# A change to a kernel

A Trainium2 kernel in Tile. Each change is traced through the code before it is run; then its result is given, and at the end why.

## The inputs

From the reference program:

~~~python
kernel_name = 'mk_sandwich_d1_jaxref_r4_2d3a0d'
~~~

The reference program's inputs, by name, type and shape:

~~~text
L0_attn_x: float32 [4, 1024, 512]
L0_attn_Wq: float32 [512, 512]
L0_attn_Wv: float32 [512, 512]
L0_attn_Wo: float32 [512, 512]
L0_attn_Wg: float32 [512, 512]
L0_attn_ln_gamma: float32 [512]
L0_attn_ln_beta: float32 [512]
L0_attn_beta: float32 [16]
L0_ffn_gate_w: float32 [512, 1536]
L0_ffn_up_w: float32 [512, 1536]
L0_ffn_down_w: float32 [1536, 512]
L0_ffn_gate_scale: float32 [1536]
L0_ffn_up_scale: float32 [1536]
L0_ffn_down_scale: float32 [512]
~~~

## The kernel

This version passes the check below. Parts that the changes do not touch are left out, as marked.

~~~python
import math
from contextlib import ExitStack
import concourse.bass as bass
import concourse.tile as tile
from concourse import mybir
from concourse.bass import ds, ts
from concourse.masks import make_identity
from concourse._compat import with_exitstack
F32 = mybir.dt.float32
I32 = mybir.dt.int32
F32R = mybir.dt.float32r
F8 = mybir.dt.float8e4
AF = mybir.ActivationFunctionType
ALU = mybir.AluOpType
P = 128
EPS = 1e-5
TINY = 2.0**-126
@with_exitstack
def retention_ffn_sandwich(
    ctx: ExitStack,
    tc: tile.TileContext,
    x: bass.AP,
# ... lines 23 to 37 left out
):
    nc = tc.nc
    NT, D = x.shape
    I = gate_w.shape[1]
    NC = D // P
    NI = I // P
    TB = 512
    NS = TB // P
    NB = NT // TB
    Q = 32
    NQ = P // Q
    const = ctx.enter_context(tc.tile_pool(name="const", bufs=1))
    wpool = ctx.enter_context(tc.tile_pool(name="weights", bufs=1))
    xpool = ctx.enter_context(tc.tile_pool(name="x", bufs=2 * NS))
    big = ctx.enter_context(tc.tile_pool(name="big", bufs=1))
    work = ctx.enter_context(tc.tile_pool(name="work", bufs=2))
    small = ctx.enter_context(tc.tile_pool(name="small", bufs=3))
    dram = ctx.enter_context(tc.tile_pool(name="dram", bufs=2 * NS, space=bass.MemoryType.DRAM))
    ps_a = ctx.enter_context(tc.tile_pool(name="ps_a", bufs=1, space=bass.MemoryType.PSUM))
    ps_f = ctx.enter_context(tc.tile_pool(name="ps_f", bufs=2, space=bass.MemoryType.PSUM))
    ps_d = ctx.enter_context(tc.tile_pool(name="ps_d", bufs=1, space=bass.MemoryType.PSUM))
    class InOrder:
        def __init__(self, engine):
            self.engine = engine
        def __getattr__(self, name):
            op = getattr(self.engine, name)
            return lambda *args, **kwargs: tc.keep_in_program_order(op(*args, **kwargs))
    pe, dve, act, pool, sp = (
        InOrder(e) for e in (nc.tensor, nc.vector, nc.scalar, nc.gpsimd, nc.sync)
    )
    def load_x(t, s, queues):
        xt = xpool.tile([P, D], F32, tag="x", name=f"x_{t}_{s}")
        w = D // len(queues)
        for h, queue in enumerate(queues):
            queue.dma_start(xt[:, ts(h, w)], x[ds(t * TB + s * P, P), ts(h, w)])
        return xt
    x_first = [load_x(0, s, [sp, act]) for s in range(NS)]
    def load_const(src, cols, name, queue=None):
        t = const.tile([P, cols], F32, tag=name, name=name)
        (queue or sp).dma_start(t, src)
        return t
    def load_square(src, name):
        w = wpool.tile([P, NC, D], F32, tag=name, name=name)
        v = src.rearrange("(c p) f -> p c f", p=P)
        for h in range(2):
            sp.dma_start(w[:, 2 * h : 2 * h + 2, :], v[:, 2 * h : 2 * h + 2, :])
        return w
    beta_sb = load_const(beta, NC, "beta_sb", act)
    wv_sb = load_square(wvT, "wv_sb")
    wq_sb = load_square(wqT, "wq_sb")
    gate_sb = wpool.tile([P, NC, I], F32R, tag="gate_sb", name="gate_sb")
    up_sb = wpool.tile([P, NC, I], F32R, tag="up_sb", name="up_sb")
    down_sb = wpool.tile([P, NI, D], F32R, tag="down_sb", name="down_sb")
# ... lines 91 to 93 left out
    PW = 2 * NC * P
# ... lines 95 to 101 left out
    ident = const.tile([P, P], F32, tag="ident", name="ident")
    make_identity(nc, ident)
    mean_r = const.tile([P, P], F32R, tag="mean_r", name="mean_r")
    mean_w = mean_r.bitcast(F32)
    dve.memset(mean_w, 1.0 / D)
    eps_sb = const.tile([P, 1], F32, tag="eps_sb", name="eps_sb")
    dve.memset(eps_sb, EPS)
    neg_low = const.tile([P, 1], F32, tag="neg_low", name="neg_low")
    dve.memset(neg_low, -(2.0**-6))
    low_unit = const.tile([P, 1], F32, tag="low_unit", name="low_unit")
    dve.memset(low_unit, 1.5 * 2.0**14)
    neg_max = const.tile([P, 1], F32, tag="neg_max", name="neg_max")
    dve.memset(neg_max, -448.0)
    nhalf = const.tile([P, NS], F32, tag="nhalf", name="nhalf")
    dve.memset(nhalf, -0.5)
    carry = const.tile([P, NC], F32, tag="carry", name="carry")
    NF = 2 * NI
    over = const.tile([P, NF], F32, tag="over", name="over")
    total = const.tile([P, 1], F32, tag="total", name="total")
    lam = const.tile([P, NC], F32, tag="lam", name="lam")
    act.activation(lam[:, 0:1], eps_sb, AF.Exp)
    def decay():
        act.activation(lam, beta_sb, AF.Exp, scale=-math.log(2.0))
        dve.tensor_scalar(lam, lam, -1.0, 1.0, ALU.mult, ALU.add)
        dve.tensor_scalar(lam, lam, TINY, 1.0, ALU.max, ALU.min)
    def scratch(n):
        t = big.tile([P, 4, PW], F32, tag="x1n", name=f"scr_{n}", bufs=2)
        return [t[:, j, :] for j in range(4)]
    s0, s1 = scratch(0), scratch(1)
    s2 = work.tile([P, PW], F32, tag="xn", name="scr_2", bufs=1)
    NFIRST = 8
    parts = s0 + s1 + [s2]
# ... lines 134 to 139 left out
    def as_dst(z, n):
        return z.rearrange("p (a b) -> p a b", a=pieces[n][0].shape[1])
    def load_piece(n):
        sp.dma_start(as_dst(parts[places[n][0]], n), pieces[n][1])
    def round_weights():
        def unit(n):
            w, c = (parts[k] for k in places[n])
            dve.tensor_scalar(c.bitcast(I32), w.bitcast(I32), 0x7F800000, None, ALU.bitwise_and)
            open_units.append((n, c))
        def finish(n):
            w, c = (parts[k] for k in places[n])
            if any(m == n for m, _ in open_units):
                units()
            dve.tensor_tensor(w, w, c, ALU.add)
            yield
            dve.tensor_tensor(pieces[n][0], as_dst(w, n), as_dst(c, n), ALU.subtract)
            for m in range(n + 1, len(pieces)):
                if freed_by[m] == n:
                    load_piece(m)
            yield
# ... lines 160 to 167 left out
    rounding = round_weights()
    def units():
        while open_units:
            _, c = open_units.pop(0)
            act.activation(c, c, AF.Relu, bias=neg_low)
            act.activation(c, c, AF.Identity, scale=1.5 * 2.0**20, bias=low_unit)
    def rounds(n, now=True):
        for _ in range(n):
            next(rounding, None)
            if now:
                units()
    def find_over():
        k = 0
        for j in range(4):
            for w in (gate_sb, up_sb, down_sb):
                v = w[:, ts(j, NI // 4), :] if w is down_sb else w[:, :, ts(j, I // 4)]
                for sign in (1.0, -1.0):
                    tag = "ret" if k >= 18 else "xn"
                    seen = work.tile(list(v.shape), F8, tag=tag, name=f"seen_{k}", bufs=2 if k >= 18 else 1)
# ... lines 187 to 193 left out
    def pass_over():
        dve.reduce_sum(total, over, mybir.AxisListType.X)
        yield
        po = ps_tile("over_all", "pa0")
        pe.matmul(po[:, :1], mean_w, total, start=True, stop=True)
        yield
        dve.tensor_scalar(total, po[:, :1], 3e38, 3e38, ALU.mult, ALU.mult)
        dve.tensor_scalar(total, total, 0.0, None, ALU.mult)
        dve.tensor_scalar(ds_sb, ds_sb, total, None, ALU.add)
        yield
    passing = pass_over()
    def stats(src, mv):
        st = small.tile([P, 6], F32, tag="st", name="st")
        dve.bn_stats(st, src)
        dve.bn_aggr(mv, st)
    def rstd_in_place(var, n):
        pool.tensor_scalar(var, var, EPS, 1.0, ALU.add, ALU.mult)
        pool.tensor_tensor(var, var, nhalf[:, :n], ALU.pow)
    def moments(src):
        mv = small.tile([P, 2], F32, tag="mv", name="mv")
        stats(src, mv)
        rstd_in_place(mv[:, 1:2], 1)
        return mv
    def center_scale(dst, src, mv):
        dve.tensor_scalar(dst, src, mv[:, 0:1], mv[:, 1:2], ALU.subtract, ALU.mult)
    def shift_scale(dst, src, mv):
        nb = small.tile([P, 1], F32, tag="nb", name="nb", bufs=1)
        act.activation(nb, mv[:, 0:1], AF.Identity, scale=-1.0)
        act.activation(nb, nb, AF.Identity, scale=mv[:, 1:2])
        act.activation(dst, src, AF.Identity, bias=nb, scale=mv[:, 1:2])
    def project(po, w, col, parts, tokens=slice(None)):
        out = po.rearrange("p (g j) -> p g j", j=Q) if len(parts[0].shape) == 4 else po
        for c in range(NC):
            for h, part in enumerate(parts):
                pe.matmul(
                    out[:, tokens], w[:, c, ts(col, P)], part[:, c, tokens],
                    start=(c == 0 and h == 0), stop=(c == NC - 1 and h == len(parts) - 1),
                )
    homes = {"pa0": ps_a, "pa1": ps_a, "pf": ps_f, "pd0": ps_d, "pd1": ps_d, "pd2": ps_d, "pd3": ps_d}
    pa_turn = [1]
    def ps_tile(name, home="pa"):
        if home == "pa":
            pa_turn[0] = 1 - pa_turn[0]
            home = f"pa{pa_turn[0]}"
        elif home[:2] == "pa":
            pa_turn[0] = int(home[2])
        return homes[home].tile([P, TB], F32, tag=home, name=name)
    def turn(src, name, home="pa"):
        pt = ps_tile(name, home).rearrange("p (c j) -> p c j", c=NC)
        for c in range(NC):
            pe.transpose(pt[:, c, :], src[:, ts(c, P)], ident)
        return pt
    def turn_by_blocks(dst, src, tag, name):
        t = work.tile([P, NQ, NC, Q], F32, tag=tag, name=name)
        dve.transpose(t, src.rearrange("p (c a i) -> p a c i", c=NC, a=NQ))
        m = dram.tile([P, NQ, NC, Q], F32, tag="turn", name=f"m{name}", bufs=3)
        for b in range(NQ):
            sp.dma_start(
                m[:, b].rearrange("(a i) c j -> i a (c j)", a=NQ),
                t[ts(b, Q)].rearrange("i a c j -> i a (c j)"),
            )
        return lambda: sp.dma_start(dst, m)
    FAST = 2
    H = TB // 2
    order = [("v", j) for j in (1, 2, 6, 7, 4, 5, 3)]
# ... lines 259 to 264 left out
    }
    squares = {"v": (wvT, wv_sb), "q": (wqT, wq_sb)}
    operands = {}
    def weight_sums():
        for k, (src, w) in squares.items():
            v = src.rearrange("(c p) f -> p c f", p=P)
            a11, a12, a21, a22 = (w[:, i : i + 2, o : o + H] for o in (0, H) for i in (0, 2))
            operands[k] = {1: v[:, 0:2, 0:H], 2: v[:, 2:4, 0:H], 4: v[:, 2:4, H:D]}
            made[k] = {5: a22, 7: a21, 6: a11, 3: a12}
            dve.tensor_tensor(a22, a21, a22, ALU.add)
            yield
            dve.tensor_tensor(a21, a11, a21, ALU.subtract)
            yield
            dve.tensor_tensor(a11, a22, a11, ALU.subtract)
            yield
            dve.tensor_tensor(a12, a12, a11, ALU.subtract)
            yield
    made = {}
    adding = weight_sums()
    def output_sums():
        v = woT.rearrange("(c p) f -> p c f", p=P)
        b11, b12, b21, b22 = (wo_sb[:, i : i + 2, o : o + H] for i in (0, 2) for o in (0, H))
        operands["o"] = {1: v[:, 0:2, 0:H], 2: v[:, 2:4, 0:H], 3: v[:, 2:4, H:D]}
        made["o"] = {5: b11, 7: b12, 6: b22, 4: b21}
        dve.tensor_tensor(b11, b12, b11, ALU.subtract)
        dve.tensor_tensor(b12, b22, b12, ALU.subtract)
        dve.tensor_tensor(b22, b22, b11, ALU.subtract)
        dve.tensor_tensor(b21, b21, b22, ALU.subtract)
    def keep_sums(k):
        for j, t in made[k].items():
            operands[k][j] = dram.tile([P, 2, H], F32, tag=f"sum_{k}{j}", name=f"dsum_{k}{j}", bufs=1)
            sp.dma_start(operands[k][j], t)
    RING = 4
    total_products = len(order) * (NB - FAST)
    fetched = [0]
    def fetch_weights():
        n = fetched[0]
        if n < total_products:
            k, j = order[n % len(order)]
            sp.dma_start(w_ring[:, n % RING], operands[k][j])
            fetched[0] += 1
    class Retention:
        def __init__(self, t, xt=None):
            self.t = t
            self.xt = xt or [load_x(t, s, [sp]) for s in range(NS)]
            self.mv = small.tile([P, NS, 2], F32, tag="mv4", name=f"mv4_{t}", bufs=2)
            self.pv, self.pq, self.pg, self.ret, self.g = {}, {}, {}, {}, {}
            self.po, self.mvo, self.x1n, self.ptx, self.kept = {}, {}, {}, {}, {}
            self.center = shift_scale if t < 2 else center_scale
            self.fast = t >= FAST
            self.made = 0
        def stats(self, s):
            stats(self.xt[s], self.mv[:, s, :])
        def rstd(self, s=None):
            if s is None:
                rstd_in_place(self.mv[:, :, 1], NS)
            else:
                rstd_in_place(self.mv[:, s, 1:2], 1)
        def new_xnT(self):
            self.xnT = big.tile([P, TB // Q, NC, Q], F32, tag="xnT", name=f"xnT_{self.t}")
            self.by_chunk = self.xnT.rearrange("p g c j -> p c g j")
        def shift(self):
            mean, rstd = self.mv[:, :, 0], self.mv[:, :, 1]
            pool.tensor_scalar(mean, mean, -1.0, 1.0, ALU.mult, ALU.mult)
            pool.tensor_tensor(mean, mean, rstd, ALU.mult)
        def norm_x(self, s, shifted=False):
            if self.t < 3:
                xn = work.tile([P, D], F32, tag="tok", name=f"xn_{self.t}_{s}", bufs=4)
            else:
                self.pair = work.tile([P, 2, D], F32, tag="xn", name=f"xn_{self.t}_{s}", bufs=1)
                xn = self.pair[:, 0, :]
            if shifted:
                mean, rstd = self.mv[:, s, 0:1], self.mv[:, s, 1:2]
                act.activation(xn, self.xt[s], AF.Identity, bias=mean, scale=rstd)
            else:
                center_scale(xn, self.xt[s], self.mv[:, s, :])
            self.x1n[s] = xn
        def turn_x(self, s, home="pa"):
            self.ptx[s] = turn(self.x1n.pop(s), f"ptx_{self.t}_{s}", home)
        def keep_x(self, s, copy=act.copy):
            copy(self.by_chunk[:, :, ts(s, NQ)], self.ptx.pop(s).rearrange("p c (b j) -> p c b j", j=Q))
        def send_x(self, s):
            if s == 0:
                self.m = dram.tile([TB, D], F32, tag="turn_x", name=f"mx_{self.t}", bufs=2)
            if self.t < 3:
                sq = work.tile([P, D], F32, tag="ret", name=f"xs_{self.t}_{s}")
            else:
                sq = self.pair[:, 1, :]
            dve.transpose(
                sq.rearrange("p (a c j) -> p a c j", a=NQ, c=NC),
                self.x1n.pop(s).rearrange("p (c a i) -> p a c i", c=NC, a=NQ),
            )
            sp.dma_start(self.m[ts(s, P), :], sq)
        def fetch_x(self):
            for a in range(NQ):
                sp.dma_start(
                    self.xnT[ts(a, Q)].rearrange("p g c j -> p g (c j)"),
                    self.m[:, ts(a, P)].rearrange("(g i) f -> i g f", i=Q),
                )
        def input_sums(self, *which, engine=pool):
            x = self.by_chunk
            b11, b12, b21, b22 = (
                x[:, i : i + 2, g : g + TB // Q // 2, :] for i in (0, 2) for g in (0, TB // Q // 2)
            )
            ts_ = [t_sums[:, k].rearrange("p c (g j) -> p c g j", j=Q) for k in range(4)]
            self.right = {1: b11, 2: b21, 3: b22, 5: ts_[0], 6: ts_[1], 7: ts_[2], 4: ts_[3]}
            ops = {1: (ts_[0], b12, b11), 2: (ts_[1], b22, ts_[0]), 3: (ts_[2], b22, b12), 4: (ts_[3], b21, ts_[1])}
            for k in which:
                dst, x, y = ops[k]
                engine.tensor_tensor(dst, x, y, ALU.subtract)
        def products(self, n=1):
            for _ in range(n):
                self.product()
        def product(self):
            k, j = order[self.made]
            n = (self.t - FAST) * len(order) + self.made
            self.made += 1
            w = w_ring[:, n % RING]
            if j in (1, 6, 5):
                bank = ps_tile(f"p{k}{j}_{self.t}", f"pa{banks[k][j]}").rearrange("p (c f) -> p c f", c=2)
                if j == 6:
                    self.bank_b = bank
                else:
                    self.bank_a = bank
            bank = self.bank_b if j in (6, 7, 4) else self.bank_a
            for o in range(2):
                out_ = bank[:, o]
                if k != "o" and len(self.right[j].shape) == 4:
                    out_ = out_.rearrange("p (g j) -> p g j", j=Q)
                for c in range(2):
                    if k == "o":
                        left, right = self.left[j][:, c, ts(o, P)], w[:, c, :]
                    else:
                        left, right = w[:, c, ts(o, P)], self.right[j][:, c]
                    pe.matmul(
                        out_, left, right,
                        start=(j in (1, 6, 5) and o == 0 and c == 0), stop=True,
                        skip_group_check=True,
                    )
            fetch_weights()
            if k == "o":
                return self.add_o(j, bank)
            c12, p1, s167 = (mids[:, m] for m in (1, 2, 3))
            if k == "v" and self.t == FAST:
                if j == 1:
                    self.p1 = work.tile([P, 2, H], F32, tag="rstd", name="p1", bufs=1)
                p1 = self.p1
            if j == 1:
                act.copy(p1, bank)
            elif j == 6:
                dve.tensor_tensor(c12, bank, p1, ALU.add)
            elif j == 7:
                dve.tensor_tensor(s167, bank, p1, ALU.add)
            elif j == 2:
                self.take(k, 0, 0, bank)
            elif j == 4:
                dve.tensor_tensor(p1, bank, p1, ALU.add)
                self.take(k, 1, 0, p1)
            elif j == 5:
                dve.tensor_tensor(s167, bank, s167, ALU.add)
                self.take(k, 1, 1, s167)
            else:
                dve.tensor_tensor(c12, bank, c12, ALU.add)
                self.take(k, 0, 1, c12)
        def y_sums(self, *which):
            y = self.y
            a11, a12, a21, a22 = (y[:, c : c + 2, ts(h, H)] for h in range(2) for c in (0, 2))
            s1, s2, s3, s4 = (t_sums[:, k] for k in range(4))
            self.left = {1: a11, 2: a12, 3: s4, 4: a22, 5: s1, 6: s2, 7: s3}
            ops = {
                1: (dve, s1, a21, a22, ALU.add), 2: (dve, s2, s1, a11, ALU.subtract),
                3: (pool, s3, a11, a21, ALU.subtract), 4: (pool, s4, a12, s2, ALU.subtract),
            }
            for k in which:
                engine, dst, x, y, op = ops[k]
                engine.tensor_tensor(dst, x, y, op)
        def add_o(self, j, bank):
            by_tile = mids.rearrange("p (r s) h f -> p r s h f", r=2)
            c11, c12, c21, c22 = (by_tile[:, r, :, h, :] for r in range(2) for h in range(2))
# ... lines 444 to 460 left out
        def take(self, k, o, h, src):
            if k == "v":
                if o == h == 0:
                    self.y = big.tile([P, NC, TB], F32, tag="y", name=f"y_{self.t}")
# ... lines 465 to 476 left out
            elif k == "q":
                y = self.y[:, ts(o, 2), ts(h, H)]
                dve.tensor_tensor(y, src, y, ALU.mult)
                if o == h == 0:
                    self.sum = work.tile([P, TB], F32, tag="rstd", name=f"ysum_{self.t}", bufs=1)
# ... lines 482 to 487 left out
            else:
                act.activation(mids[:, 2 * o + h], src, AF.Silu)
        def v(self, c, home="pa", tokens=slice(None)):
            if c not in self.pv:
                self.pv[c] = ps_tile(f"pv_{self.t}_{c}", home)
            project(self.pv[c], wv_sb, c, [self.by_chunk], tokens)
        def scan(self, c):
            home = big if self.t == 1 and c > 1 else work
            tag, bufs = ("fuse", 3) if home is big else ("ret", 2)
            self.ret[c] = ret = home.tile([P, TB], F32, tag=tag, name=f"ret_{self.t}_{c}", bufs=bufs)
# ... lines 498 to 506 left out
            dve.tensor_copy(carry[:, c : c + 1], ret[:, TB - 1 : TB])
        def q(self, c, home="pa", tokens=slice(None)):
            if c not in self.pq:
                self.pq[c] = ps_tile(f"pq_{self.t}_{c}", home)
            project(self.pq[c], wq_sb, c, [self.by_chunk], tokens)
        def y_of(self, c):
            if c == 0:
                self.y = big.tile([P, NC, TB], F32, tag="y", name=f"y_{self.t}")
                self.sum = work.tile([P, TB], F32, tag="rstd", name=f"ysum_{self.t}", bufs=1)
            y = self.y
            dve.tensor_tensor(y[:, c, :], self.pq.pop(c), self.ret.pop(c), ALU.mult)
            if c == 1:
                pool.tensor_tensor(self.sum, y[:, 0, :], y[:, 1, :], ALU.add)
            elif c > 1:
                pool.tensor_tensor(self.sum, self.sum, y[:, c, :], ALU.add)
        def halves(self):
            self.hi, self.lo = (
                work.tile([P, TB], F32R, tag="ret", name=f"half_{self.t}") for _ in range(2)
            )
            act.copy(self.hi, self.sum)
            dve.tensor_tensor(self.lo, self.sum, self.hi, ALU.subtract)
        def average(self, dst):
            if self.t == 0:
                pe.matmul(dst, mean_w, self.sum, start=True, stop=True)
            else:
                pe.matmul(dst, mean_r, self.hi, start=True, stop=False)
                pe.matmul(dst, mean_r, self.lo, start=False, stop=True)
        def mean(self):
            self.mu = ps_tile(f"mu_{self.t}", "pa1" if self.fast else "pa")
            self.average(self.mu)
        def center_y(self):
            y = self.y
            self.sum = work.tile([P, TB], F32, tag="rstd", name=f"sqsum_{self.t}", bufs=1)
            for c in range(NC):
                dve.tensor_tensor(y[:, c, :], y[:, c, :], self.mu, ALU.subtract)
                if c == 0:
                    act.activation(self.sum, y[:, 0, :], AF.Square)
                else:
                    sq = work.tile([P, TB], F32, tag="ret", name=f"sq_{self.t}_{c}")
                    act.activation(sq, y[:, c, :], AF.Square)
                    pool.tensor_tensor(self.sum, self.sum, sq, ALU.add)
        def var(self):
            var = ps_tile(f"var_{self.t}", "pa1" if self.fast else "pa")
            self.average(var)
            self.sum = work.tile([P, TB], F32, tag="rstd", name=f"rstd_{self.t}", bufs=1)
            act.activation(self.sum, var, AF.Sqrt, bias=eps_sb)
        def rstd_y(self):
            dve.reciprocal(self.sum, self.sum)
        def gate(self, c, home="pa"):
            self.pg[c] = ps_tile(f"pg_{self.t}_{c}", home)
            project(self.pg[c], wg_sb, c, [self.by_chunk])
        def silu(self, c):
            home = big if self.t == 0 and c == 3 else work
            tag, bufs = ("fuse", 3) if home is big else ("tok", 4) if self.t == 1 and c == 0 else ("sg", 3)
            self.g[c] = home.tile([P, TB], F32, tag=tag, name=f"g_{self.t}_{c}", bufs=bufs)
            act.activation(self.g[c], self.pg.pop(c), AF.Silu)
        def g_of(self, c, home="pa"):
            self.gate(c, home)
            self.silu(c)
        def scale_y(self, c):
            y = self.y
            dve.scalar_tensor_tensor(
                y[:, c, :], y[:, c, :], gamma_sb[:, c : c + 1], self.sum, ALU.mult, ALU.mult
            )
        def gate_y(self, c):
            y = self.y[:, c, :]
            if self.fast:
                y = y.rearrange("p (h f) -> p h f", h=2)
                g = mids[:, 2 * (c // 2) : 2 * (c // 2) + 2, c % 2, :]
            else:
                g = self.g.pop(c)
            dve.scalar_tensor_tensor(y, y, lnb_sb[:, c : c + 1], g, ALU.add, ALU.mult)
        def z(self, c):
            self.scale_y(c)
            self.gate_y(c)
        def o(self, s, home="pa"):
            self.po[s] = ps_tile(f"po_{self.t}_{s}", home)
            for c in range(NC):
                pe.matmul(
                    self.po[s], self.y[:, c, ts(s, P)], wo_sb[:, c, :],
                    start=(c == 0), stop=(c == NC - 1),
                )
        def o_moments(self, s):
            self.mvo[s] = moments(self.po[s])
        def x1_of(self, s):
            self.x1n[s] = work.tile([P, D], F32, tag="tok", name=f"x1n_{self.t}_{s}", bufs=4)
            center = shift_scale if self.fast else self.center
            center(self.x1n[s], self.po.pop(s), self.mvo[s])
            pool.tensor_tensor(self.xt[s], self.xt[s], self.x1n[s], ALU.add)
            self.kept[s] = dram.tile([P, D], F32, tag="kept", name=f"kept_{self.t}_{s}")
            sp.dma_start(self.kept[s], self.xt[s])
        def x1_moments(self, s):
            self.mvo[s] = moments(self.xt[s])
        def x1n_of(self, s, center=None):
            (center or self.center)(self.x1n[s], self.xt[s], self.mvo.pop(s))
        def new_x1nT(self):
            self.x1nT = big.tile(
                [P, 2, NC, TB], F32R, tag="x1n", name=f"x1nT_{self.t}", bufs=2
            )
            self.pt = {}
        def turn_x1n(self, s, home="pa"):
            self.pt[s] = turn(self.x1n.pop(s), f"pt1_{self.t}_{s}", home)
        def move_x1n(self, s):
            x1n = self.x1n.pop(s)
            dst = x1n.rearrange("p (b c j) -> p b c j", b=NQ, c=NC)
            self.pt[s] = dst.rearrange("p b c j -> p c b j")
            return turn_by_blocks(dst, x1n, "ret", f"xs1_{self.t}_{s}")
        def part(self, h, s):
            part = self.x1nT[:, h, :, ts(s, P)]
            if len(self.pt[s].shape) == 4:
                part = part.rearrange("p c (b j) -> p c b j", j=Q)
            return part
        def upper_of(self, s):
            act.copy(self.part(0, s), self.pt[s])
        def rest_of(self, s):
            dve.tensor_tensor(self.part(1, s), self.pt[s], self.part(0, s), ALU.subtract)
            self.pt.pop(s)
    class Ffn:
        def __init__(self, a):
            self.t, self.kept = a.t, a.kept
            self.parts = [a.x1nT[:, 0], a.x1nT[:, 1]]
            self.f, self.g = {}, {}
            self.last = self.t == NB - 1
            self.lag = 4 if self.last else 2
            if self.last:
                self.more = [
                    big.tile([P, 2, 2, TB], F32R, tag=tag, name=f"more_{tag}") for tag in ("xnT", "y")
                ]
        def gate(self, i):
            pg = ps_f.tile([P, TB], F32, tag="pf", name=f"pfg_{self.t}_{i}")
            project(pg, gate_sb, i, self.parts)
            self.g[i] = work.tile([P, TB], F32, tag="sg", name=f"gate_{self.t}_{i}", bufs=3)
            act.activation(self.g[i], pg, AF.Silu, scale=gs_sb[:, i : i + 1])
        def up(self, i):
            self.pu = ps_f.tile([P, TB], F32, tag="pf", name=f"pfu_{self.t}_{i}")
            project(self.pu, up_sb, i, self.parts)
        def fuse(self, i):
            g = self.g[i]
            dve.scalar_tensor_tensor(g, self.pu, us_sb[:, i : i + 1], g, ALU.mult, ALU.mult)
            k = i % 7
            if self.last and k > 2:
                f = self.more[(k - 3) // 2][:, (k - 3) % 2, :, :]
            else:
                f = big.tile([P, 2, TB], F32R, tag="fuse", name=f"fuse_{self.t}_{i}", bufs=3)
            act.copy(f[:, 0, :], g)
            self.f[i] = f
        def rest(self, i):
            f = self.f[i]
            dve.tensor_tensor(f[:, 1, :], self.g.pop(i), f[:, 0, :], ALU.subtract)
        def sums(self):
            self.pds = [ps_tile(f"pd_{self.t}_{s}", f"pd{s}") for s in range(NS)]
        def down(self, i, tokens=None):
            f = self.f[i]
            for s in range(NS) if tokens is None else tokens:
                for h in range(2):
                    pe.matmul(
                        self.pds[s], f[:, h, ts(s, P)], down_sb[:, i, :],
                        start=(i == 0 and h == 0), stop=(i == NI - 1 and h == 1),
                    )
        def fetch(self):
            self.x1 = []
            for s in range(NS):
                x1 = xpool.tile([P, D], F32, tag="x", name=f"x1_{self.t}_{s}")
                sp.dma_start(x1, self.kept[s])
                self.x1.append(x1)
            self.d = [None] * NS
            self.mv = small.tile([P, NS, 2], F32, tag="mv4", name=f"mvd_{self.t}", bufs=2)
        def scale(self, s):
            self.d[s] = work.tile([P, D], F32, tag="tok", name=f"d_{self.t}_{s}", bufs=4)
            dve.tensor_tensor(self.d[s], self.pds[s], ds_sb, ALU.mult)
        def stats(self, s):
            stats(self.d[s], self.mv[:, s, :])
        def rstd(self, s=None):
            if s is None:
                rstd_in_place(self.mv[:, :, 1], NS)
            else:
                rstd_in_place(self.mv[:, s, 1:2], 1)
        def shift(self):
            mean, rstd = self.mv[:, :, 0], self.mv[:, :, 1]
            pool.tensor_scalar(mean, mean, -1.0, 1.0, ALU.mult, ALU.mult)
            pool.tensor_tensor(mean, mean, rstd, ALU.mult)
        def norm_shifted(self, s):
            mean, rstd = self.mv[:, s, 0:1], self.mv[:, s, 1:2]
            act.activation(self.d[s], self.d[s], AF.Identity, bias=mean, scale=rstd)
        def root(self, s):
            var = self.mv[:, s, 1:2]
            act.activation(var, var, AF.Sqrt, bias=eps_sb)
        def inverse(self, s):
            var = self.mv[:, s, 1:2]
            dve.reciprocal(var, var)
        def norm(self, s, center=center_scale):
            center(self.d[s], self.d[s], self.mv[:, s, :])
        def add(self, s, engine=pool):
            if engine is dve and s == NS - 1:
                return self.add_halves(s)
            engine.tensor_tensor(self.d[s], self.d[s], self.x1[s], ALU.add)
            if self.t == 0:
                late[s] = dram.tile([P, D], F32, tag="late", name=f"late_{s}", bufs=NS)
                sp.dma_start(late[s], self.d[s])
            else:
                self.store(s)
        def add_halves(self, s):
            for h, queue in enumerate((sp, act)):
                cols = ts(h, D // 2)
                dve.tensor_tensor(self.d[s][:, cols], self.d[s][:, cols], self.x1[s][:, cols], ALU.add)
                queue.dma_start(out[ds(self.t * TB + s * P, P), cols], self.d[s][:, cols])
        def store(self, s):
            sp.dma_start(out[ds(self.t * TB + s * P, P), :], self.d[s])
    late = {}
    def fetch_late():
        for s in range(NS):
            d = work.tile([P, D], F32, tag="tok", name=f"late_{s}", bufs=4)
            sp.dma_start(d, late[s])
            late[s] = d
    def store_late():
        for s in range(NS):
            act.activation(late[s], late[s], AF.Identity, bias=total)
            sp.dma_start(out[ds(s * P, P), :], late[s])
    def warm(n):
        for _ in range(n):
            pe.matmul(idle, mean_w, mean_w, start=True, stop=True)
    idle = ps_d.tile([P, P], F32, tag="pd0", name="idle")
# ... lines 729 to 759 left out
    wo_sb = load_square(woT, "wo_sb")
# ... lines 761 to 867 left out
    for t in range(NB):
        f, n = Ffn(a), None
        fast = b is not None and b.fast
        for i in range(NI):
# ... lines 872 to 907 left out
            if t == 0 and i in (5, 6):
                n.norm_x(2 * i - 10, True)
                n.norm_x(2 * i - 9, True)
            for _ in range(look[i][0] if t == 1 else 0):
                next(search)
            if fast and i < 10:
                b.product()
            if t == 2 and i == 0:
                next(passing)
            if fast and i == 2:
                l.stats(0)
# ... lines 919 to 962 left out
            if fast and i == 9:
                b.x1_moments(0)
                b.x1_moments(1)
            if fast and i == 10:
                b.x1_of(2)
                b.x1_of(3)
            units()
            f.up(i)
            if n and i == 11:
                n.input_sums()
                n.product()
            f.fuse(i)
            if t == 0 and i == 10:
                load = b.move_x1n(2)
# ... lines 977 to 982 left out
                b.x1n_of(3, center_scale)
            if fast and i == 11:
                f.rest(10)
            if n and i == 11:
                n.input_sums(*((3, 4) if fast else (1, 2)))
            if t == 0 and i == 11:
                b.upper_of(2)
            if fast and i == 9:
# ... lines 991 to 994 left out
                for load in loads:
                    load()
                if n:
                    n.input_sums(1, 2)
            if fast and i == 11:
                for s in range(2):
                    b.upper_of(s)
# ... lines 1002 to 1004 left out
            if t == 2 and i == 0:
                next(passing)
            if fast and i < 6:
                b.products(2 if i == 1 else 1)
            if fast and i == 2:
                l.stats(1)
            if fast and i == 3:
# ... lines 1012 to 1042 left out
            if fast and i == 10:
                b.x1_moments(2)
                b.x1_moments(3)
                b.x1n_of(2)
            if t == 0:
                if i == 3:
                    rounds(2, now=False)
# ... lines 1050 to 1080 left out
            if n and t == 0 and i == 7:
                n.fetch_x()
            if t == 0 and i == 9:
                w_ring = wpool.tile([P, RING, 2, H], F32, tag="wv_sb", name="w_ring")
                for _ in range(RING // 2):
                    fetch_weights()
            if t == 0 and i in (8, 9):
                keep_sums("vq"[i - 8])
# ... lines 1089 to 1102 left out
            if n and i == 11:
# ... lines 1104 to 1111 left out
                b.rest_of(3)
                if t == 0:
                    n.input_sums(3, engine=dve)
            if fast and (i < 3 or i in (7, 8)):
                b.product()
            if fast and i == 2:
                l.stats(2)
            if fast and i == 3:
                b.mean()
                b.center_y()
            if fast and i == 4:
                b.product()
                b.var()
                b.rstd_y()
            if n and i == 11:
                n.products(2 if t else 1)
                if t == 0:
                    n.input_sums(4, engine=dve)
                    f.rest(11)
            if n and t > 0 and i == 5:
                n.stats(0)
                n.stats(1)
            if t == 1 and i == 0:
                output_sums()
                keep_sums("o")
            if t == 0 and i == 10:
                t_sums = wpool.tile([P, 4, 2, H], F32, tag="wq_sb", name="t_sums")
                mids = wpool.tile([P, 4, 2, H], F32, tag="wg_sb", name="mids")
            if b and i == 4 and 0 < t < NB - 2:
# ... lines 1141 to 1168 left out
def kernel(**inputs):
# ... lines 1170 to 1172 left out
    def given(name):
        return _np.asarray(inputs[name])
    def by_partition(a):
        return a.reshape(-1, P).T
    x = given("L0_attn_x")
    B, L, D = x.shape
# ... lines 1179 to 1197 left out
    for name, a in laid.items():
        a = _np.ascontiguousarray(a)
        arrays[f"in_{name}"] = a
        args.append(nc.dram_tensor(f"in_{name}", a.shape, mybir.dt.from_np(a.dtype), kind="ExternalInput").ap())
    out = nc.dram_tensor("out_0", (B * L, D), F32, kind="ExternalOutput").ap()
# ... lines 1203 to 1207 left out
~~~

## The check

Each version is built for the chip and then run in the instruction-level simulator with its race detector on. The run must end, and the outputs must be finite and agree with the reference within bounds. A version can fail by a data race, a semaphore race, a deadlock, NaN or inf, wrong values, a read of memory that it has not written, or a refusal by the build. The simulator fills memory that was never written with NaN and refuses most reads of bytes that still belong to an earlier tile. Tile gives a tile its slot at its first write; tiles of one tag take their slots in the order in which the code first writes them, while other ready work may be reordered; a deadlock over slots is found when the kernel is built. The race detector takes semaphore waits and drains, with what follows from them, as order. Queue order serves between TensorE's matmuls and transposes, except in the row-tile case below; on another engine it does not order a compute instruction's write after an earlier compute instruction's read, whatever the distance. It also counts as data races, when nothing orders them, two engines on one PSUM bank and 32-partition quadrant, reads included; two matmuls from different row tiles of one tiling mode into one bank and quadrant; and two Pool instructions in which different Q7 cores both read or both write the same 16 partitions, the cores being counted from each operand's start partition. A wait on an engine's compute instruction covers its earlier compute instructions. Most reads of SBUF or PSUM bytes last written under another tensor's name are refused, padding included.

## Change 1, to the kernel above

~~~diff
--- before.py
+++ after.py
@@ -265,6 +265,13 @@
     }
     squares = {"v": (wvT, wv_sb), "q": (wqT, wq_sb)}
     operands = {}
+    PARTS = FAST + 1
+    LOW = 2.0**-12
+    TOP_MASK = -4096
+    stream = order * (PARTS - FAST)
+    late_stream = [(k, c, part) for k in "vqg" for c in range(NC) for part in ("top", "low", "diff")]
+    late_stream += [("o", j) for k, j in order if k == "o"]
+    stream += late_stream * (NB - PARTS)
     def weight_sums():
         for k, (src, w) in squares.items():
             v = src.rearrange("(c p) f -> p c f", p=P)
@@ -282,9 +289,10 @@
     made = {}
     adding = weight_sums()
     def output_sums():
-        v = woT.rearrange("(c p) f -> p c f", p=P)
         b11, b12, b21, b22 = (wo_sb[:, i : i + 2, o : o + H] for i in (0, 2) for o in (0, H))
-        operands["o"] = {1: v[:, 0:2, 0:H], 2: v[:, 2:4, 0:H], 3: v[:, 2:4, H:D]}
+        operands["o"] = {}
+        made["o"] = {1: b11, 2: b21, 3: b22}
+        keep_sums("o")
         made["o"] = {5: b11, 7: b12, 6: b22, 4: b21}
         dve.tensor_tensor(b11, b12, b11, ALU.subtract)
         dve.tensor_tensor(b12, b22, b12, ALU.subtract)
@@ -294,15 +302,74 @@
         for j, t in made[k].items():
             operands[k][j] = dram.tile([P, 2, H], F32, tag=f"sum_{k}{j}", name=f"dsum_{k}{j}", bufs=1)
             sp.dma_start(operands[k][j], t)
+    class Splitter:
+        def __init__(self):
+            self.room = wpool.tile([P, 4, D], F32, tag="wo_sb", name="split_room")
+            self.units = [(k, c) for k in "vqg" for c in range(NC)]
+            self.sources = {"v": wvT, "q": wqT, "g": wgT}
+            self.n = 0
+        def of(self, n):
+            k, c = self.units[n]
+            w, top = self.room[:, 2 * (n % 2)], self.room[:, 2 * (n % 2) + 1]
+            return k, c, w, top
+        def load(self, n):
+            if n < len(self.units):
+                k, c, w, _ = self.of(n)
+                src = self.sources[k].rearrange("(c p) f -> p c f", p=P)[:, :, ts(c, P)]
+                sp.dma_start(w.rearrange("p (c f) -> p c f", c=NC), src)
+                parts = operands[k, c] = {
+                    part: dram.tile([P, D], F32, tag=f"{part}_{k}{c}", name=f"d{part}_{k}{c}", bufs=1)
+                    for part in ("top", "low", "diff")
+                }
+                sp.dma_start(parts["top"].rearrange("p (c f) -> p c f", c=NC), src)
+        def begin(self):
+            self.load(0)
+        def split(self):
+            if self.n < len(self.units):
+                _, _, w, top = self.of(self.n)
+                dve.tensor_scalar(top.bitcast(I32), w.bitcast(I32), TOP_MASK, None, ALU.bitwise_and)
+                dve.tensor_tensor(w, w, top, ALU.subtract)
+                dve.scalar_tensor_tensor(top, top, -LOW, w, ALU.mult, ALU.add)
+                pool.tensor_scalar(w, w, 1.0 / LOW, 1.0, ALU.mult, ALU.mult)
+        def store(self):
+            if self.n < len(self.units):
+                k, c, w, top = self.of(self.n)
+                self.load(self.n + 1)
+                sp.dma_start(operands[k, c]["diff"], top)
+                sp.dma_start(operands[k, c]["low"], w)
+                self.n += 1
     RING = 4
-    total_products = len(order) * (NB - FAST)
-    fetched = [0]
+    fetched, taken = [0], [0]
+    rings = {}
     def fetch_weights():
         n = fetched[0]
-        if n < total_products:
-            k, j = order[n % len(order)]
-            sp.dma_start(w_ring[:, n % RING], operands[k][j])
-            fetched[0] += 1
+        change = len(order) * (PARTS - FAST)
+        if n == len(stream) or (n >= change and taken[0] < change):
+            return
+        if n == change:
+            rings[True] = wpool.tile([P, RING, D], F32R, tag="wv_sb", name="w_ring_parts")
+        ring = rings[n >= change].bitcast(F32)[:, n % RING]
+        what = stream[n]
+        if len(what) == 2:
+            unit = operands[what[0]][what[1]]
+            sp.dma_start(ring.rearrange("p (c f) -> p c f", c=2), unit)
+        else:
+            sp.dma_start(ring, operands[what[:2]][what[2]])
+        fetched[0] += 1
+    def next_unit(*what):
+        n = taken[0]
+        assert stream[n] == what, (stream[n], what)
+        taken[0] += 1
+        return rings[n >= len(order) * (PARTS - FAST)][:, n % RING]
+    gaps = {
+        -2: [("begin", "v", 0)], -1: [("end", "v", 0), ("begin", "v", 1)],
+        0: [("end", "v", 1)], 1: [("begin", "v", 2)], 2: [("end", "v", 2), ("begin", "v", 3)],
+        3: [("end", "v", 3)], 4: [("begin", "q", 0)], 5: [("end", "q", 0), ("begin", "q", 1)],
+        6: [("end", "q", 1)], 7: [("begin", "q", 2)], 8: [("end", "q", 2), ("begin", "q", 3)],
+        9: [("end", "q", 3)], 10: [("begin", "g", 0)], 12: [("end", "g", 0)],
+        13: [("begin", "g", 1)], 14: [("end", "g", 1)], 15: [("begin", "g", 2)],
+        16: [("end", "g", 2)], 17: [("begin", "g", 3)], 18: [("end", "g", 3)],
+    }
     class Retention:
         def __init__(self, t, xt=None):
             self.t = t
@@ -312,7 +379,9 @@
             self.po, self.mvo, self.x1n, self.ptx, self.kept = {}, {}, {}, {}, {}
             self.center = shift_scale if t < 2 else center_scale
             self.fast = t >= FAST
-            self.made = 0
+            self.by_parts = t >= PARTS
+            self.made = 21 if self.by_parts else 0
+            self.bank = {}
         def stats(self, s):
             stats(self.xt[s], self.mv[:, s, :])
         def rstd(self, s=None):
@@ -321,7 +390,8 @@
             else:
                 rstd_in_place(self.mv[:, s, 1:2], 1)
         def new_xnT(self):
-            self.xnT = big.tile([P, TB // Q, NC, Q], F32, tag="xnT", name=f"xnT_{self.t}")
+            kind = F32R if self.by_parts else F32
+            self.xnT = big.tile([P, TB // Q, NC, Q], kind, tag="xnT", name=f"xnT_{self.t}")
             self.by_chunk = self.xnT.rearrange("p g c j -> p c g j")
         def shift(self):
             mean, rstd = self.mv[:, :, 0], self.mv[:, :, 1]
@@ -356,11 +426,87 @@
             )
             sp.dma_start(self.m[ts(s, P), :], sq)
         def fetch_x(self):
+            xnT = self.xnT.bitcast(F32)
             for a in range(NQ):
                 sp.dma_start(
-                    self.xnT[ts(a, Q)].rearrange("p g c j -> p g (c j)"),
+                    xnT[ts(a, Q)].rearrange("p g c j -> p g (c j)"),
                     self.m[:, ts(a, P)].rearrange("(g i) f -> i g f", i=Q),
                 )
+        def new_parts(self):
+            self.low = wpool.tile([P, NC, TB], F32R, tag="wq_sb", name=f"low_{self.t}")
+            self.diff = wpool.tile([P, NC, TB], F32R, tag="wo_sb", name=f"diff_{self.t}")
+            self.top = big.tile([P, 4, TB], F32, tag="y", name=f"top_{self.t}")
+        def quarter(self, part, k):
+            n = TB // Q // 4
+            if part is self.xnT:
+                return self.by_chunk[:, :, k * n : k * n + n]
+            if part is self.top:
+                return part[:, k].rearrange("p (c g j) -> p c g j", c=NC, j=Q)
+            return part[:, :, ts(k, n * Q)].rearrange("p c (g j) -> p c g j", j=Q)
+        def tops_of(self, *which):
+            for k in which:
+                x, top = (self.quarter(z, k).bitcast(I32) for z in (self.xnT, self.top))
+                dve.tensor_scalar(top, x, TOP_MASK, None, ALU.bitwise_and)
+        def lows_of(self, *which, engine=dve):
+            for k in which:
+                x, top = self.quarter(self.xnT, k).bitcast(F32), self.quarter(self.top, k)
+                engine.tensor_tensor(self.quarter(self.low, k), x, top, ALU.subtract)
+        def diffs_of(self, *which):
+            for k in which:
+                low, top = self.quarter(self.low, k).bitcast(F32), self.quarter(self.top, k)
+                dve.scalar_tensor_tensor(
+                    self.quarter(self.diff, k), low, -1.0 / LOW, top, ALU.mult, ALU.add
+                )
+        def pass_of(self, bank, k, c, part):
+            w = next_unit(k, c, part).rearrange("p (c f) -> p c f", c=NC)
+            x = {"top": self.by_chunk, "low": self.low, "diff": self.diff}[part]
+            out_ = bank.rearrange("p (g j) -> p g j", j=Q) if part == "top" else bank
+            for i in range(NC):
+                pe.matmul(
+                    out_, w[:, i, :], x[:, i], start=part == "top" and i == 0, stop=True,
+                    skip_group_check=True,
+                )
+            fetch_weights()
+        def begin(self, k, c, home):
+            bank = self.bank[k, c] = ps_tile(f"p{k}{c}_{self.t}", home)
+            self.pass_of(bank, k, c, "top")
+            self.pass_of(bank, k, c, "low")
+            act.activation(bank, bank, AF.Copy, scale=1.0 + LOW)
+        def end(self, k, c):
+            bank = self.bank.pop((k, c))
+            self.pass_of(bank, k, c, "diff")
+            if k == "v":
+                if c == 0:
+                    self.y = big.tile([P, NC, TB], F32, tag="y", name=f"y_{self.t}")
+                first = (self.t * TB) % seq == 0
+                dve.tensor_tensor_scan(
+                    self.y[:, c, :], lam[:, c : c + 1].to_broadcast([P, TB]), bank,
+                    0.0 if first else carry[:, c : c + 1], ALU.mult, ALU.add,
+                )
+                dve.tensor_copy(carry[:, c : c + 1], self.y[:, c, TB - 1 : TB])
+            elif k == "q":
+                y = self.y
+                dve.tensor_tensor(y[:, c, :], bank, y[:, c, :], ALU.mult)
+                if c == 0:
+                    self.sum = work.tile([P, TB], F32, tag="rstd", name=f"ysum_{self.t}", bufs=1)
+                elif c == 1:
+                    pool.tensor_tensor(self.sum, y[:, 0, :], y[:, 1, :], ALU.add)
+                else:
+                    pool.tensor_tensor(self.sum, self.sum, y[:, c, :], ALU.add)
+            else:
+                act.activation(self.mid(c), bank, AF.Silu)
+        def gap(self, n, count=1):
+            if not self.by_parts:
+                return self.products(count)
+            for what, k, c in gaps.get(n, ()):
+                if what == "end":
+                    self.end(k, c)
+                elif (k, c) in (("g", 1), ("g", 2)):
+                    self.begin(k, c, "pa0")
+                else:
+                    self.begin(k, c, f"pa{c % 2}")
+        def mid(self, c):
+            return mids[:, c].rearrange("p h f -> p (h f)")
         def input_sums(self, *which, engine=pool):
             x = self.by_chunk
             b11, b12, b21, b22 = (
@@ -377,9 +523,8 @@
                 self.product()
         def product(self):
             k, j = order[self.made]
-            n = (self.t - FAST) * len(order) + self.made
             self.made += 1
-            w = w_ring[:, n % RING]
+            w = next_unit(k, j).bitcast(F32).rearrange("p (c f) -> p c f", c=2)
             if j in (1, 6, 5):
                 bank = ps_tile(f"p{k}{j}_{self.t}", f"pa{banks[k][j]}").rearrange("p (c f) -> p c f", c=2)
                 if j == 6:
@@ -429,7 +574,9 @@
         def y_sums(self, *which):
             y = self.y
             a11, a12, a21, a22 = (y[:, c : c + 2, ts(h, H)] for h in range(2) for c in (0, 2))
-            s1, s2, s3, s4 = (t_sums[:, k] for k in range(4))
+            if self.by_parts and 1 in which:
+                self.t_sums = wpool.tile([P, 4, 2, H], F32, tag="wq_sb", name=f"t_sums_{self.t}")
+            s1, s2, s3, s4 = ((self.t_sums if self.by_parts else t_sums)[:, k] for k in range(4))
             self.left = {1: a11, 2: a12, 3: s4, 4: a22, 5: s1, 6: s2, 7: s3}
             ops = {
                 1: (dve, s1, a21, a22, ALU.add), 2: (dve, s2, s1, a11, ALU.subtract),
@@ -570,7 +717,9 @@
             )
         def gate_y(self, c):
             y = self.y[:, c, :]
-            if self.fast:
+            if self.by_parts:
+                g = self.mid(c)
+            elif self.fast:
                 y = y.rearrange("p (h f) -> p h f", h=2)
                 g = mids[:, 2 * (c // 2) : 2 * (c // 2) + 2, c % 2, :]
             else:
@@ -910,8 +1059,15 @@
                 n.norm_x(2 * i - 9, True)
             for _ in range(look[i][0] if t == 1 else 0):
                 next(search)
-            if fast and i < 10:
+            if fast and i < 7:
+                b.gap(3 * i)
+            if fast and 7 <= i < 10:
                 b.product()
+            if t == 1 and i == 9:
+                for _ in range(RING - 1):
+                    fetch_weights()
+            if t == 1 and 1 <= i < 9:
+                splitter.split()
             if t == 2 and i == 0:
                 next(passing)
             if fast and i == 2:
@@ -963,14 +1119,20 @@
             if fast and i == 9:
                 b.x1_moments(0)
                 b.x1_moments(1)
+            if fast and i == 10 and n:
+                n.diffs_of(0, 1)
             if fast and i == 10:
                 b.x1_of(2)
                 b.x1_of(3)
             units()
             f.up(i)
+            if t == 1 and i in (2, 3, 4, 7):
+                splitter.store()
+                splitter.split()
+            if t == 0 and i == 11:
+                n.input_sums()
             if n and i == 11:
-                n.input_sums()
-                n.product()
+                n.gap(-2)
             f.fuse(i)
             if t == 0 and i == 10:
                 load = b.move_x1n(2)
@@ -983,8 +1145,8 @@
                 b.x1n_of(3, center_scale)
             if fast and i == 11:
                 f.rest(10)
-            if n and i == 11:
-                n.input_sums(*((3, 4) if fast else (1, 2)))
+            if n and i == 11 and not n.by_parts:
+                n.input_sums(1, 2)
             if t == 0 and i == 11:
                 b.upper_of(2)
             if fast and i == 9:
@@ -995,7 +1157,10 @@
                 for load in loads:
                     load()
                 if n:
-                    n.input_sums(1, 2)
+                    n.new_parts()
+                    n.tops_of(0, 1, 2, 3)
+                    n.lows_of(0, 1, engine=pool)
+                    n.lows_of(2, 3)
             if fast and i == 11:
                 for s in range(2):
                     b.upper_of(s)
@@ -1005,7 +1170,7 @@
             if t == 2 and i == 0:
                 next(passing)
             if fast and i < 6:
-                b.products(2 if i == 1 else 1)
+                b.gap(3 * i + 1, 2 if i == 1 else 1)
             if fast and i == 2:
                 l.stats(1)
             if fast and i == 3:
@@ -1043,6 +1208,8 @@
             if fast and i == 10:
                 b.x1_moments(2)
                 b.x1_moments(3)
+                if n:
+                    n.diffs_of(2, 3)
                 b.x1n_of(2)
             if t == 0:
                 if i == 3:
@@ -1081,7 +1248,7 @@
             if n and t == 0 and i == 7:
                 n.fetch_x()
             if t == 0 and i == 9:
-                w_ring = wpool.tile([P, RING, 2, H], F32, tag="wv_sb", name="w_ring")
+                rings[False] = wpool.tile([P, RING, D], F32, tag="wv_sb", name="w_ring")
                 for _ in range(RING // 2):
                     fetch_weights()
             if t == 0 and i in (8, 9):
@@ -1112,7 +1279,9 @@
                 b.rest_of(3)
                 if t == 0:
                     n.input_sums(3, engine=dve)
-            if fast and (i < 3 or i in (7, 8)):
+            if fast and i < 3:
+                b.gap(3 * i + 2)
+            if fast and i in (7, 8):
                 b.product()
             if fast and i == 2:
                 l.stats(2)
@@ -1120,11 +1289,13 @@
                 b.mean()
                 b.center_y()
             if fast and i == 4:
-                b.product()
+                b.gap(14)
                 b.var()
                 b.rstd_y()
+            if fast and i == 5 and b.by_parts:
+                b.gap(17)
             if n and i == 11:
-                n.products(2 if t else 1)
+                n.gap(-1, 1)
                 if t == 0:
                     n.input_sums(4, engine=dve)
                     f.rest(11)
@@ -1134,6 +1305,10 @@
             if t == 1 and i == 0:
                 output_sums()
                 keep_sums("o")
+                splitter = Splitter()
+                splitter.begin()
+            if t == 1 and 1 <= i < 9:
+                splitter.store()
             if t == 0 and i == 10:
                 t_sums = wpool.tile([P, 4, 2, H], F32, tag="wq_sb", name="t_sums")
                 mids = wpool.tile([P, 4, 2, H], F32, tag="wg_sb", name="mids")
~~~

### Trace

1. The diff in order.
   - Constants: PARTS = 3, LOW = 2^-12, mask -4096; `stream` is one `order` plus (NB-3) copies of `late_stream` (36 split units + the "o" units).
   - `output_sums`: raw quadrants 1, 2, 3 of `wo_sb` also go to DRAM before the sums.
   - `Splitter`: a [P,4,512] tile in tag `wo_sb`, and 36 DRAM tiles.
   - `fetch_weights`/`next_unit`/`gaps`: a second ring in tag `wv_sb`, F32R.
   - `Retention`: F32R `xnT`; `low` (tag `wq_sb`), `diff` (`wo_sb`), `top` (`y`); three-pass products into pa0/pa1.
   - `y_sums`, `gate_y`: per-block `t_sums`, `mid(c)`.
   - Main loop: `gap` calls, splitter calls, three prefetches, `new_parts`/`tops_of`/`lows_of`/`diffs_of`.
   The hidden lines (order's tail, `banks`, parts of add_o, scan, take, other loop lines) cannot be checked.

2. Arithmetic. With w = wt+wl, x = xt+xl, L = LOW: after top and low the bank holds wt·xt + wl·xl/L, and ACT multiplies it by 1+L. The diff pass adds (wl - L·wt)(xt - xl/L) = wl·xt - wl·xl/L - L·wt·xt + wt·xl. The sum is wt·xt + wl·xl + wl·xt + wt·xl, which is exact. `split` stores wl/L as "low" and wl - L·wt as "diff"; `diffs_of` makes xt - xl/L. The signs agree.

3. Does the top pass see xt and wt? It reads unmasked words as F32R. That is right if the F32R read drops the low 12 bits. The Trainium skill does not say what an F32R read keeps. The mask of 12 bits and the exact residue (12 significant bits at most) fit such a read; a rounding read would leave an error near 2^-12. This stays a risk to the values.

4. PSUM bits. `start=part == "top" and i == 0` clears the bank's bits and writes all 512 columns, setting them. Then 3 top, 4 low and 4 diff matmuls add. ACT rewrites the bank between low and diff. The PSUM page of the Trainium skill states that ScalarE writes leave `has_written` alone, and that a matmul without `first_mm` adds onto engine data where the bit is set. The bits are set, so diff accumulates. The PE/ACT/PE order comes from Tile's tracking of the tile.

5. Stream order. Gap events: v0 begin (-2); v0 end, v1 begin (-1); v1 end (0); v2 begin (1); v2 end, v3 begin (2); v3 end (3); and so on to g3 end (18). Units consumed: top, low, then diff, per (k,c), exactly `late_stream`. Called gaps: 3i for i<7; 3i+1 for i<6; 3i+2 for i<3; 14; 17. Gap 11 is never called and has no entry; gap 18 comes at i=6. No event is lost and the assert holds for the visible calls.

6. Ring. `made = 21` implies order length 28, so change = 28 and 28 % 4 = 0. Up to unit 27 the old ring serves. A fetch at n=28 returns while taken<28. The product with n=27 sets taken=28, its fetch opens `w_ring_parts`, and the three at t=1, i=9 make fetched=32. Is that product at i=9 the last? Visible calls for block 2 give 2+23 = 25 of 28, so hidden lines hold the rest; `x1_of(2)` at i=10 needs them done before. The prefetch right behind the i=9 product fits it being number 28. Middle trip: taken=29 fetches n=32 into slot 0, just read by unit 28; the write follows those matmuls.

7. Splitter. Splits: i=1..8 gives 8, plus i in (2,3,4,7) gives 4: 12. Stores: 4+8 = 12. Trip i=1: split 0, store 0 (loads unit 1). Trip i=2: split 1, store 1, split 2, store 2. Last, i=8: split 11, store 11, with load(12) skipped. Rooms alternate; load n+1 overwrites the pair whose DMA reads were issued one unit before, which Tile tracks. All DRAM units exist before the i=9 fetches. A DRAM-to-DRAM copy makes "top".

8. `output_sums`. `made["o"] = {1: b11, 2: b21, 3: b22}` matches the old views v[:,0:2,0:H], v[:,2:4,0:H], v[:,2:4,H:D]. The DMAs are recorded before the DVE writes; the seven tags differ. `wo_sb` is then read only by `keep_sums`, so `split_room` gets its slot.

9. Slots of new tiles. At t=1, i=9 `top` takes tag y from y_2 and `low` takes wq_sb from `t_sums`. Both were read by block 2's "o" products. Could one such product come after `new_parts`? Then in-order DVE would wait on a later matmul. By step 6 the last is before it as far as printed lines show. `diff` at i=10 takes wo_sb from `split_room`, whose last DMA was issued at i=8. y_3 is first written at v0's end (i=11), after `diffs_of(2, 3)` at i=10 read `top`. `t_sums_3` needs low_3 released; it reads a22, which needs g3, whose diff pass follows its low pass, so the tile is free. Every tag keeps 8192 bytes per partition, so space does not grow.

10. Banks pa0/pa1. g0 on pa0 (gaps 10 to 12), mean on pa1 at i=3 after q3 ended at gap 9; g1 on pa0 (13, 14), var on pa1; g2 on pa0 (15, 16), g3 on pa1 (17, 18). v0 on pa0 ends before v2 begins. At t=2, i=0 `over_all` sits in pa0, and `begin v2` at gap 1 wants pa0 directly after a `next(passing)`. If that call was the matmul, v2 waits for DVE's read of `po`, in a later hidden call. Does that read depend on v2? Only if it stands behind gap 2's scan. If the old v5 product also reopened pa0 there, as `banks` may say, the read stood before it; no cycle then.

11. Operands. `quarter` views are [P, 4, 4, 32], the same rank as the old `input_sums` views; low, diff and top quarters fold to two free dims. Bitwise operands are both I32, the immediate a raw pattern. Pool touches SBUF only, all 128 partitions on each side, so Q7 cores keep to their own. The scan reads one PSUM input, and `q`'s multiply reads one. `tops_of` covers all four quarters, as do `lows_of` and `diffs_of`, before gap -2, so nothing unwritten is read; `fetch_x` writes `xnT` by a bitcast of the same tile.

12. `gate_y` reads `mid(c)`, written by Silu at each g end; the old g products also ended at i=6's first call for t≥2, so the hidden `gate_y` calls still come later.

13. Weighing: no certain fault appears. The remaining risks are the F32R read (step 3), hidden product calls against steps 6 and 9, and the pa0 hand-over in step 10. The riskiest new access is the diff pass onto the ACT-scaled bank, closed by `start=part == "top" and i == 0`, which leaves the bits set. The forecast is a pass.

Verdict before the run: it passes the check (chance of passing: 73 in 100).

### Result

The version passed the check.

## Why change 1 passed

A near version deadlocked:

~~~text
DeadlockException: Deadlock detected!
Tile nb2_2725 (needed by I-2726, InstTensorCopy from kernel.py::64) is waiting for a slot of tag 'tok' of pool 'work' (bufs=4); all of that tag's slots are held by d_1_0_2700, d_1_1_2702, d_1_2_2704, d_1_3_2706.
If the tiles on a line above must be live at the same time, raise bufs= for their tag or give some of them another tag.
  line 1383, in kernel: with tile.TileContext(nc) as tc:
~~~

From that version to this one:

~~~diff
--- before.py
+++ after.py
@@ -476,9 +476,4 @@
             bank = self.bank.pop((k, c))
             self.pass_of(bank, k, c, "diff")
-            if self.t==3:
-                dd=dram.tile([P,512],F32,tag=f"dbg{k}{c}",name=f"dbg{k}{c}",bufs=1)
-                tt=work.tile([P,512],F32,tag="tok",name="nb2",bufs=4)
-                act.copy(tt,bank)
-                sp.dma_start(dd,tt)
             if k == "v":
                 if c == 0:
@@ -1070,5 +1065,5 @@
                 b.product()
             if t == 1 and i == 9:
-                for _ in range(RING):
+                for _ in range(RING - 1):
                     fetch_weights()
             if t == 1 and 1 <= i < 9:
~~~

The near version added a `tok` tile named `nb2` in `end`, first written by `act.copy(tt,bank)`. Its message says all 4 slots were held by `d_1_0` to `d_1_3`. Those tiles come from `scale`, and `l.stats(0)` and `l.stats(1)`, printed for `fast and i == 2`, still have to read such tiles. Likely the blocked copy is that of block 3's q1 end at gap 6, in trip t = 2. ACT is kept in program order, so later ACT work on the `d` tiles stands behind the copy that waits for their slots. In the passing version `end` opens no `tok` tile: v results go from `bank` straight into `self.y[:, c, :]`, q sums into `rstd`, and gates into `mids`.

The rule is the message's: when all of a tag's slots are held, one must free before the next tile's first write.

Another tight spot is the ring. If the i=9 product is the last old one, which the printed lines do not settle, it fetches unit 28, `range(RING - 1)` fetches 29 to 31, and `n % RING` fills slots 0 to 3. A fourth fetch, which `range(RING)` in the near version would make, would then put unit 32 over unread unit 28; that version's build stopped at the deadlock, so this was never run. The rescaled bank holds because only the top pass has `start` true, and the PSUM page says ScalarE writes leave the bits alone.

The trace in hindsight. The forecast was right. Steps 4, 6 and 9 carry it: bits left set, no unit fetched over an unread one, and slots freed in order. Step 11 says "low, diff and top quarters fold to two free dims"; the top quarter is 512 contiguous elements of `part[:, k]`, so it folds to one, while low and diff fold to two. Nothing turns on it. Step 6 took the i=9 product as number 28 though 25 calls are printed, so its count of 32 fetched units is not shown either. Steps 9, 10 and 12 also leaned on left-out lines. The pass settles, for the simulator, the F32R doubt of step 3, though not for a chip; the pa0 hand-over of step 10, a question of slots, was settled when the kernel was built. No step looked at the `tok` tag, which `end` does not use.

To carry over. When a helper called between another block's steps gains a tile, check at each call which tiles of that tag are still to be read, and whether their readers stand behind the new write on an engine kept in program order. When a ring's consumer changes, count prefetched units against its slots.
